# A change to a kernel

A Trainium2 kernel in Tile for eight cores. Each change is traced through the code before it is run; then its result is given, and at the end why.

## The inputs

From the reference program:

~~~python
kernel_name = 'mk_decoder_postln_d1_seqx_r8_2a934d'
~~~

The reference program's inputs, by name, type and shape, before any split over the cores:

~~~text
x: bfloat16 [2, 256, 512]
ctx_4096: bfloat16 [2, 512, 512]
L0_attn_Wq: bfloat16 [512, 512]
L0_attn_bq: bfloat16 [512]
L0_attn_Wk: bfloat16 [512, 512]
L0_attn_bk: bfloat16 [512]
L0_attn_Wv: bfloat16 [512, 512]
L0_attn_bv: bfloat16 [512]
L0_attn_Wo: bfloat16 [512, 512]
L0_attn_bo: bfloat16 [512]
L0_xattn_Wq_w: bfloat16 [512, 512]
L0_xattn_Wq_b: bfloat16 [512]
L0_xattn_Wk_w: bfloat16 [512, 512]
L0_xattn_Wk_b: bfloat16 [512]
L0_xattn_fn_w: bfloat16 [512]
L0_xattn_qn_w: bfloat16 [512]
L0_xattn_kn_w: bfloat16 [512]
L0_ffn_w_gate: bfloat16 [256, 512]
L0_ffn_s_wgate: bfloat16 [256]
L0_ffn_w_up: bfloat16 [256, 512]
L0_ffn_s_wup: bfloat16 [256]
L0_ffn_w_down: bfloat16 [512, 256]
L0_ffn_s_wdown: bfloat16 [512]
L0_ffn_inv_gate: bfloat16 [512]
L0_ffn_inv_up: bfloat16 [512]
L0_ffn_inv_inter: bfloat16 [256]
~~~

## The kernel

This version passes the check below.

~~~python
from concourse import mybir, bass, dve_ops
from concourse.libnrt import PhysicalAddress, logical_to_physical_core_id, get_dma_mask_from_physical
from concourse.kernels.custom_comms.operand import DstId, remote_transfer
ACT = mybir.ActivationFunctionType
OP = mybir.AluOpType
AX = mybir.AxisListType
BF = mybir.dt.bfloat16
F32 = mybir.dt.float32
H = mybir.dt.float16
G4 = ("core_b", "hbm")
THR = 64.0 ** 2
POOL = [mybir.EngineType.Pool]
def input_shard_spec():
    a = ("core_a",)
    return {
        "x": (a, None, None),
        "ctx_4096": (a, None, None),
        "L0_attn_Wq": (G4, None), "L0_attn_bq": (G4,),
        "L0_attn_Wk": (G4, None), "L0_attn_bk": (G4,),
        "L0_attn_Wv": (G4, None), "L0_attn_bv": (G4,),
    }
def kernel(tc, ins, outs):
    nc = tc.nc
    i = {k.replace("L0_", ""): v for k, v in ins.items()}
    with tc.sbuf_pool(name="sb", bufs=1) as sb, tc.psum_pool(name="ps", bufs=7) as ps, tc.manual_schedule():
        body(tc, nc, i, outs[0], sb, ps)
def body(tc, nc, i, out, sb, ps):
    PE, V, A, P, S = nc.tensor, nc.vector, nc.scalar, nc.gpsimd, nc.sync
    def T(shape, dt, name):
        return sb.tile(shape, dt, name=name)
    def bank(shape, dt, name):
        return ps.tile(shape, dt, name=name, tag="bank")
    def mm(o, l, r, a=False, z=False, pos=None):
        kw = {} if pos is None else {"tile_position": pos}
        PE.matmul(o, lhsT=l, rhs=r, start=a, stop=z, skip_group_check=True, **kw)
    def load(eng, name, shape, src, dt=BF):
        t = T(shape, dt, name)
        eng.dma_start(out=t[:], in_=src)
        return t
    def row(k):
        return i[k][:].unsqueeze(0)
    def tiles(k, n=128):
        return i[k].rearrange("(k p) d -> p k d", p=n)
    xt = T([128, 2, 512], BF, "xt")
    xv = i["x"][0].rearrange("(k p) d -> p k d", p=128)
    S.dma_start(out=xt[:, 0, :], in_=xv[:, 0, :])
    A.dma_start(out=xt[:, 1, :], in_=xv[:, 1, :])
    wq = load(S, "wq", [128, 512], i["attn_Wq"][:, :])
    A.preload_act_table_set("natural_log_exp_and_others")
    g = A.partition_id() % 4
    wk = load(S, "wk", [128, 512], i["attn_Wk"][:, :])
    wv = load(S, "wv", [128, 512], i["attn_Wv"][:, :])
    fnB = load(S, "fnB", [128, 512], row("xattn_fn_w").to_broadcast([128, 512]))
    co = load(A, "co", [128, 512], i["ctx_4096"][0][bass.ds(g * 128, 128), :])
    wk2 = load(S, "wk2", [128, 4, 512], tiles("xattn_Wk_w"))
    bkB = load(S, "bkB", [128, 512], row("xattn_Wk_b").to_broadcast([128, 512]))
    gs = S.partition_id() % 4
    xob = T([65, 512], BF, "xob")
    S.dma_start(out=xob[0:64, :], in_=i["x"][0][bass.ds(gs * 64, 64), :])
    S.dma_start(out=xob[64:65, :], in_=row("attn_bo"))
    wo = load(S, "wo", [128, 4, 512], tiles("attn_Wo"))
    wq2 = load(S, "wq2", [128, 4, 512], tiles("xattn_Wq_w"))
    bqB = load(S, "bqB", [128, 512], row("xattn_Wq_b").to_broadcast([128, 512]))
    cx = load(S, "cx", [128, 4, 512], i["ctx_4096"][0].rearrange("(k p) d -> p k d", p=128))
    wg = T([128, 2, 512], BF, "wg")
    wu = T([128, 2, 512], BF, "wu")
    wd = T([128, 4, 256], BF, "wd")
    invB = T([128, 2, 256], BF, "invB")
    iiB = T([128, 128], BF, "iiB")
    def late_loads():
        S.dma_start(out=wg[:], in_=tiles("ffn_w_gate"))
        S.dma_start(out=wu[:], in_=tiles("ffn_w_up"))
        for h in range(2):
            hs = slice(64 * h, 64 * h + 64)
            for n, k in enumerate(["ffn_inv_gate", "ffn_inv_up"]):
                S.dma_start(out=invB[hs, n, :], in_=row(k)[:, 256 * h:256 * h + 256].to_broadcast([64, 256]))
        S.dma_start(out=wd[:], in_=tiles("ffn_w_down"))
        for h in range(2):
            hs = slice(64 * h, 64 * h + 64)
            S.dma_start(out=iiB[hs, :], in_=row("ffn_inv_inter")[:, 128 * h:128 * h + 128].to_broadcast([64, 128]))
    idf = T([128, 128], F32, "idf")
    P.memset(idf[:], 0.0)
    P.affine_select(out=idf[:], in_=idf[:], pattern=[[-1, 128]], compare_op=OP.not_equal, fill=1.0, base=0, channel_multiplier=1)
    cm = T([128, 128], BF, "cm")
    P.memset(cm[:], 0.0)
    P.affine_select(out=cm[:], in_=cm[:], pattern=[[1, 128]], compare_op=OP.is_ge, fill=-1e30, base=0, channel_multiplier=-1)
    bqa = load(P, "bqa", [128, 1], i["attn_bq"][:].unsqueeze(1))
    bvB = load(P, "bvB", [128, 128], row("attn_bv").to_broadcast([128, 128]))
    vr = T([20, 128], BF, "vr")
    for n, k in enumerate(["xattn_fn_w", "xattn_qn_w", "xattn_kn_w", "ffn_s_wdown"]):
        P.dma_start(out=vr[4 * n:4 * n + 4, :], in_=i[k][:].rearrange("(c p) -> c p", p=128))
    warm = T([128, 512], BF, "warm")
    V.memset(warm[:], 0.0)
    onesh = T([128, 64], H, "onesh")
    V.memset(onesh[:], 1.0)
    idb = T([128, 128], BF, "idb")
    V.tensor_copy(out=idb[:], in_=idf[:])
    idh = T([128, 128], H, "idh")
    V.tensor_copy(out=idh[:], in_=idf[:])
    onesc = T([128, 1], H, "onesc")
    V.memset(onesc[:], 1.0)
    meanc = T([128, 1], BF, "meanc")
    V.memset(meanc[:], 1.0 / 512)
    onesp = T([128, 2, 32], H, "onesp")
    V.memset(onesp[:], 0.0)
    V.memset(onesp[:, 0, 0:16], 1.0)
    V.memset(onesp[:, 1, 16:32], 1.0)
    vpad = T([128, 2, 4, 2, 32], H, "vpad")
    V.memset(vpad[:], 0.0)
    eps6 = T([128, 1], F32, "eps6")
    V.memset(eps6[:], 1e-6)
    xi = T([128, 129], F32, "xi")
    V.memset(xi[:, 128:129], 127e-8)
    xs = T([128, 2, 257], F32, "xs")
    V.memset(xs[:, :, 256:257], 127e-8)
    lne6 = T([128, 1], F32, "lne6")
    V.memset(lne6[:], -13.815510557964274)
    eps5 = T([128, 1], F32, "eps5")
    V.memset(eps5[:], 1e-5)
    rb = T([128, 1], F32, "rb")
    V.memset(rb[:], 1536.0)
    one1 = T([128, 1], F32, "one1")
    V.memset(one1[:], 1.0)
    fm = T([128, 4, 2], H, "fm")
    V.memset(fm[:], 1.0)
    hm = T([128, 2], F32, "hm")
    idj = idf[:].rearrange("p (j e) -> p j e", j=4)
    V.tensor_reduce(out=hm[:, 0:1], in_=idj[:, :, 0:16], axis=AX.XY, op=OP.add)
    V.tensor_reduce(out=hm[:, 1:2], in_=idj[:, :, 16:32], axis=AX.XY, op=OP.add)
    bonf = T([128, 8], F32, "bonf")
    V.tensor_reduce(out=bonf[:], in_=idf[:].rearrange("p (h e) -> p h e", h=8), axis=AX.X, op=OP.add)
    V.tensor_scalar(out=hm[:], in0=hm[:], scalar1=0.25, scalar2=None, op0=OP.mult)
    evs = [T([128, 512], BF, f"ev{b}") for b in range(4)]
    for t in evs:
        V.memset(t[:].bitcast(F32), 0.0)
    KT = T([128, 4, 512], H, "KT")
    aT = T([128, 4, 64], H, "aT")
    R4 = T([128, 4, 3], F32, "R4")
    fin = T([128, 256], BF, "fin")
    idx = T([65, 64], BF, "idx")
    P.tensor_copy(out=idx[0:64, :], in_=idf[0:64, 0:64])
    P.memset(idx[64:65, :], 1.0)
    cof = T([128, 512], H, "cof")
    P.tensor_tensor(out=cof[:], in0=co[:], in1=fnB[:], op=OP.mult)
    for n, k in enumerate(["ffn_s_wgate", "ffn_s_wup"]):
        P.dma_start(out=vr[16 + 2 * n:18 + 2 * n, :], in_=i[k][:].rearrange("(c p) -> c p", p=128))
    with tc.collective(replica_groups=[list(range(8))], shared_outs=[KT[:], aT[:], R4[:], *[t[:] for t in evs]], sems=7) as cc:
        bones = T([128, 8], BF, "bones")
        busyb = ps.tile([128, 512], F32, name="busyb", bufs=1)
        def busy(n, cols=512):
            for _ in range(n):
                mm(busyb[:, 0:cols], warm[:, 0:128], warm[:, 0:cols], True, True)
        def trb(srcs, dt=BF):
            p = srcs[0].shape[0]
            t = bank([128, len(srcs), p], dt, "tr")
            for c, b in enumerate(srcs):
                PE.transpose(out=t[:, c, :], in_=b, identity=(idb if dt == BF else idh)[0:p, 0:p])
            return t
        def cols(src):
            return [src[:, c * 128:(c + 1) * 128] for c in range(src.shape[-1] // 128)]
        def ev(e, o, src):
            (e.tensor_copy if e is V else e.copy)(out=o, in_=src)
        def wtr(dst, src, kt, c, e):
            t = trb([src[:, k, c * 128:(c + 1) * 128] for k in range(kt)])
            ev(e, dst[:, c, :], t[:].rearrange("p k q -> p (k q)"))
        def wtr2(dst, src, c, e):
            t = trb([src[:, k, (c + m) * 128:(c + m + 1) * 128] for m in range(2) for k in range(2)], H)
            ev(e, dst[:, c:c + 2, :], t[:].rearrange("p (m k) q -> p m (k q)", m=2))
        def mask(s):
            mm(s[:, :, 0:128], idb[:], cm[:].unsqueeze(1).to_broadcast([128, 2, 128]), True, False)
        def rstd(name, src, eps, scale=1.0):
            t = T([128, src.shape[-1]], F32, name + "_l")
            A.activation(out=t[:], in_=src, func=ACT.Ln, bias=eps[:] if eps is not None else 0.0, scale=scale)
            r = T([128, src.shape[-1]], F32, name)
            A.activation(out=r[:], in_=t[:], func=ACT.Exp, scale=-0.5)
            return r
        def sumsq(src, acc, start):
            V.tensor_tensor_reduce(out=junk[:, 0:src.shape[-1]], in0=src, in1=src, scale=1.0 / 512, scalar=start, op0=OP.mult, op1=OP.add, accum_out=acc)
        def halves(o, src, op, s2=None, op2=OP.bypass, hh=range(2)):
            for h in hh:
                hs, ho = slice(64 * h, 64 * h + 64), slice(64 - 64 * h, 128 - 64 * h)
                V.tensor_scalar(out=o[hs, :], in0=src[hs, :], scalar1=src[ho, :], scalar2=s2[hs, :] if hasattr(s2, "shape") else s2, op0=op, op1=op2)
        junk = T([128, 512], F32, "junk")
        junk2 = T([128, 512], F32, "junk2")
        def gather(sem, dst_of, src_of):
            for arm in tc.SwitchCoreId(POOL, n=4 * 128):
                r = arm.logical % 8
                taken, trs = 0, []
                for d in range(4):
                    peer = arm.logical - r + (r // 4) * 4 + d
                    pa_ = PhysicalAddress.from_phys(logical_to_physical_core_id(peer, arm.node_id_4, trn_type="TRN2"))
                    free = get_dma_mask_from_physical(arm.pa.phys, pa_.phys) & ~taken
                    es = [e for e in range(16) if free >> e & 1][:4]
                    assert len(es) == 4 and pa_.rid == arm.pa.rid
                    m = sum(1 << e for e in es)
                    taken |= m
                    trs.append(remote_transfer(dst_ids=[DstId(rid=pa_.rid, pnc=pa_.pnc)], dma_engine_mask=m, remote_sem=sem.sem, src=src_of(d), dst=dst_of(r % 4)))
                cc.remote_dma_fused(trs)
        def half(t, c):
            return t[:, c % 2, (c // 2) * 64:(c // 2) * 64 + 64]
        sk, sa, sr, *se = cc.sems
        xs_ = T([65, 256], F32, "xs_")
        n = 256
        P.tensor_tensor(out=xs_[:, 0:n], in0=xob[:, 0:n], in1=xob[:, n:2 * n], op=OP.add)
        while n > 1:
            n //= 2
            P.tensor_tensor(out=xs_[:, 0:n], in0=xs_[:, 0:n], in1=xs_[:, n:2 * n], op=OP.add)
        P.tensor_scalar(out=xs_[:, 0:1], in0=xs_[:, 0:1], scalar1=-1.0 / 512, scalar2=None, op0=OP.mult)
        wqT, wkT, wvT = (T([128, 4, 128], BF, n) for n in ("wqT", "wkT", "wvT"))
        xT = T([128, 4, 256], BF, "xT")
        pT0 = T([128, 4, 2, 256], BF, "pT0")
        pT1 = T([128, 4, 2, 128], BF, "pT1")
        busy(4)
        tx0 = trb(cols(xt[:, 0, :]))
        ev(V, xT[:, :, 0:128], tx0[:])
        tx1 = trb(cols(xt[:, 1, :]))
        ev(A, xT[:, :, 128:256], tx1[:])
        tq = trb(cols(wq))
        ev(V, wqT[:], tq[:])
        bqf = T([128, 1], F32, "bqf")
        V.tensor_copy(out=bqf[:], in_=bqa[:])
        tk = trb(cols(wk))
        ev(A, wkT[:], tk[:])
        so = T([128, 1], F32, "so")
        R3 = T([128, 3], F32, "R3")
        A.activation(out=junk2[:], in_=co[:], func=ACT.Square, accum_out=so[:])
        busy(1, 256)
        pq = bank([128, 256], F32, "pq")
        for c in range(4):
            mm(pq[:], wqT[:, c, :], xT[:, c, :], c == 0, c == 3)
        pk = bank([128, 256], F32, "pk")
        for c in range(4):
            mm(pk[:], wkT[:, c, :], xT[:, c, :], c == 0, c == 3)
        tv = trb(cols(wv))
        qm = T([128, 2, 256], H, "qm")
        kT = T([128, 256], H, "kT")
        V.scalar_tensor_tensor(out=qm[:], in0=pq[:].unsqueeze(1).to_broadcast([128, 2, 256]), scalar=bqf[:], in1=hm[:].unsqueeze(2).to_broadcast([128, 2, 256]), op0=OP.add, op1=OP.mult)
        ev(A, kT[:], pk[:])
        lo = T([128, 1], F32, "lo")
        A.activation(out=lo[:], in_=so[:], func=ACT.Ln, bias=eps6[:], scale=1.0 / 512)
        A.activation(out=R3[:, 2:3], in_=lo[:], func=ACT.Exp, scale=0.5)
        A.activation(out=R3[:, 0:1], in_=lo[:], func=ACT.Exp, scale=-0.5)
        ev(V, wvT[:], tv[:])
        V.tensor_copy(out=bones[:], in_=bonf[:])
        sqk = T([128, 3, 256], BF, "sqk")
        V.tensor_tensor(out=sqk[:, 0, :], in0=kT[:], in1=kT[:], op=OP.mult)
        V.tensor_tensor(out=sqk[:, 1:3, :], in0=qm[:], in1=qm[:], op=OP.mult)
        sb0 = [bank([128, 2, 256], F32, f"s0{j}") for j in range(4)]
        for j in range(4):
            mask(sb0[j])
        for e in range(2):
            for j in range(4):
                mm(sb0[j][:, e, :], kT[32 * j:32 * j + 32, 0:128], qm[32 * j:32 * j + 32, e, :], False, True, (32 * j, 0))
        for j in range(4):
            A.activation(out=pT0[:, j], in_=sb0[j][:], func=ACT.Exp)
        wk2T = T([128, 4, 512], BF, "wk2T")
        woT = T([128, 4, 512], H, "woT")
        wq2T = T([128, 4, 512], H, "wq2T")
        coT = T([128, 4, 128], H, "coT")
        tco = trb(cols(cof), H)
        pvv = bank([128, 2, 128], F32, "pvv")
        for kt in range(2):
            for c in range(4):
                mm(pvv[:, kt, :], xT[:, c, kt * 128:(kt + 1) * 128], wvT[:, c, :], kt == 0 and c == 0, c == 3)
        pv5 = pvv[:].rearrange("p k (j e d) -> p k j e d", j=4, e=2)
        bv5 = bvB[:].rearrange("p (j e d) -> p j e d", j=4, e=2)
        ev(V, coT[:], tco[:])
        pn = bank([128, 4, 8], F32, "pn")
        for kt in range(2):
            mm(pn[:, kt, :], sqk[:, 0, 128 * kt:128 * kt + 128], bones[:], kt == 0, True)
        for kt in range(2):
            for e in range(2):
                mm(pn[:, 2 + kt, :], sqk[:, 1 + e, 128 * kt:128 * kt + 128], bones[:], False, e == 1)
        nb = T([128, 2], BF, "nb")
        V.tensor_reduce(out=nb[:], in_=pn[:].rearrange("p (u k) h -> p u (k h)", u=2), axis=AX.X, op=OP.max)
        for e in range(2):
            for kt in range(2):
                V.tensor_tensor(out=vpad[:, kt, :, e, e * 16:(e + 1) * 16], in0=pv5[:, kt, :, e, :], in1=bv5[:, :, e, :], op=OP.add)
        sb1 = [bank([128, 2, 128], F32, f"s1{j}") for j in range(4)]
        ptn = bank([1, 2, 128], BF, "ptn")
        for u in range(2):
            PE.transpose(out=ptn[:, u, :], in_=nb[:, u:u + 1], identity=idb[:])
        n2 = T([1, 2], F32, "n2")
        V.tensor_reduce(out=n2[:], in_=ptn[:], axis=AX.X, op=OP.max)
        flag = T([1, 1], mybir.dt.int32, "flag")
        V.tensor_scalar(out=flag[:], in0=n2[:, 0:1], scalar1=n2[:, 1:2], scalar2=THR, op0=OP.mult, op1=OP.is_gt)
        for js in ((0, 1), (2, 3)):
            for j in js:
                mask(sb1[j])
            for e in range(2):
                for j in js:
                    mm(sb1[j][:, e, :], kT[32 * j:32 * j + 32, 128:256], qm[32 * j:32 * j + 32, e, 128:256], False, True, (32 * j, 0))
        for j in range(4):
            A.activation(out=pT1[:, j], in_=sb1[j][:], func=ACT.Exp)
        pa = bank([128, 256], F32, "pa")
        pl = bank([128, 256], F32, "pl")
        def av(kt):
            for dst, lf in ((pl, lambda j, e: onesp[:, e, :]), (pa, lambda j, e: vpad[:, kt, j, e, :])):
                for e in range(2):
                    for j in range(4):
                        mm(dst[32 * j:32 * j + 32, kt * 128:256], lf(j, e), (pT1 if kt else pT0)[:, j, e, :], kt == 0 and e == 0, e == 1, (0, 32 * j))
        av(0)
        big = nc.values_load(flag[0:1, 0:1], engines=(mybir.EngineType.PE, mybir.EngineType.DVE, mybir.EngineType.Activation), min_val=0, max_val=1, skip_runtime_bounds_check_because="a comparison's result")
        selc = T([128, 4], F32, "selc")
        par = T([128, 2], F32, "par")
        with tc.If(big > 0):
            sel = T([128, 4, 128], BF, "sel")
            V.tensor_reduce(out=selc[:], in_=idf[:, 0:8].rearrange("p (j e) -> p j e", e=2), axis=AX.X, op=OP.add)
            V.tensor_copy(out=sel[:], in_=selc[:].unsqueeze(2).to_broadcast([128, 4, 128]))
            V.tensor_reduce(out=par[:], in_=idf[:, 0:8].rearrange("p (j e) -> p e j", e=2), axis=AX.X, op=OP.add)
            nm = T([128, 2, 256], BF, "nm")
            V.memset(nm[:], 0.0)
            mxb = T([128, 2, 8], BF, "mxb")
            for qt in range(2):
                n = 128 * (qt + 1)
                for j in range(4):
                    pm = bank([128, 2, 256], F32, "pm")
                    mm(pm[:, :, n - 128:n], cm[:], idb[:].unsqueeze(1).to_broadcast([128, 2, 128]), True, False)
                    for e in range(2):
                        mm(pm[:, e, 0:n], qm[32 * j:32 * j + 32, e, qt * 128:(qt + 1) * 128], kT[32 * j:32 * j + 32, 0:n], False, True, (32 * j, 0))
                    V.tensor_reduce(out=mxb[:, qt, 2 * j:2 * j + 2], in_=pm[:, :, 0:n], axis=AX.X, op=OP.max, negate=True)
                pmt = bank([8, 128], BF, "pmt")
                PE.transpose(out=pmt[:], in_=mxb[:, qt, :], identity=idb[:])
                for e in range(2):
                    V.tensor_scalar(out=nm[0:8, e, qt * 128:(qt + 1) * 128], in0=pmt[:], scalar1=par[0:8, e:e + 1], scalar2=None, op0=OP.mult)
            for kt in range(2):
                n = 256 - 128 * kt
                for j in range(4):
                    s = bank([128, 2, n], F32, "s")
                    mask(s)
                    mm(s[:], sel[:, j, :], nm[:, :, kt * 128:256], False, False)
                    mm(s[:], kT[32 * j:32 * j + 32, kt * 128:(kt + 1) * 128], qm[32 * j:32 * j + 32, :, kt * 128:256], False, True, (32 * j, 0))
                    A.activation(out=(pT1 if kt else pT0)[:, j], in_=s[:], func=ACT.Exp)
            av(0)
        av(1)
        lnl = T([128, 256], F32, "lnl")
        rl = T([128, 256], F32, "rl")
        mine = T([128, 4, 64], H, "mine")
        A.activation(out=lnl[:], in_=pl[:], func=ACT.Ln)
        A.activation(out=rl[:], in_=lnl[:], func=ACT.Exp, scale=-1.0)
        wtr(wk2T, wk2, 4, 0, V)
        V.tensor_tensor(out=mine[:].rearrange("p g t -> p (g t)"), in0=pa[:], in1=rl[:], op=OP.mult)
        gather(sa, lambda q: aT[:, q, :], lambda d: mine[:, d, :])
        cc.wait_inc(sa, 16, acquire=[aT[:]])
        wtr(wk2T, wk2, 4, 1, A)
        wtr(wk2T, wk2, 4, 2, V)
        wtr(wk2T, wk2, 4, 3, A)
        dgo = T([128, 128], H, "dgo")
        V.tensor_scalar(out=dgo[:], in0=idh[:], scalar1=R3[:, 2:3], scalar2=None, op0=OP.mult)
        epsk = T([128, 1], F32, "epsk")
        V.tensor_scalar(out=epsk[:], in0=so[:], scalar1=1e-6 / 512, scalar2=1e-12, op0=OP.mult, op1=OP.add)
        fn = T([128, 4, 512], H, "fn")
        f4 = T([128, 4], F32, "f4")
        def fn_v(k):
            V.tensor_tensor_reduce(out=fn[:, k, :], in0=cx[:, k, :], in1=fnB[:], scale=1.0, scalar=0.0, op0=OP.mult, op1=OP.add, accum_out=f4[:, k:k + 1])
        fn_v(0)
        wb = bank([128, 4], F32, "wb")
        for c in range(4):
            for k in range(4):
                mm(wb[:, c:c + 1], wo[:, k, c * 128:(c + 1) * 128], meanc[:], c == 0 and k == 0, k == 3)
        wbar = T([128, 4], F32, "wbar")
        V.tensor_scalar(out=wbar[:], in0=wb[:], scalar1=-1.0, scalar2=None, op0=OP.mult)
        def wctr(dst, src, c, w, e):
            t = trb([src[:, k, c * 128:(c + 1) * 128] for k in range(4)], src.dtype)
            f = t[:].rearrange("p k q -> p (k q)")
            if e is V:
                V.tensor_scalar(out=dst[:, c, :], in0=f, scalar1=w, scalar2=None, op0=OP.add)
            else:
                A.activation(out=dst[:, c, :], in_=f, func=ACT.Identity, bias=w)
        wctr(woT, wo, 0, wbar[:, 0:1], A)
        fn_v(1)
        xoc = T([65, 512], H, "xoc")
        V.tensor_scalar(out=xoc[:], in0=xob[:], scalar1=xs_[:, 0:1], scalar2=None, op0=OP.add)
        myk = T([128, 4, 128], H, "myk")
        for m in range(2):
            pk2 = bank([128, 2, 128], F32, f"pk2{m}")
            for u in range(2):
                f = slice(256 * m + 128 * u, 256 * m + 128 * u + 128)
                for c in range(4):
                    mm(pk2[:, u, :], wk2T[:, c, f], coT[:, c, :], u == 0 and c == 0, False)
                mm(pk2[:, u, :], bkB[:, f], dgo[:], False, True)
            ev((V, A)[m], myk[:, 2 * m:2 * m + 2, :], pk2[:])
        for arm in tc.SwitchCoreId(POOL, n=4 * 128):
            r = arm.logical % 8
            for o in (2, 3, 1):
                peer = arm.logical - r + (r // 4) * 4 + (r ^ o) % 4
                pa_ = PhysicalAddress.from_phys(logical_to_physical_core_id(peer, arm.node_id_4, trn_type="TRN2"))
                es = [e for e in range(16) if get_dma_mask_from_physical(arm.pa.phys, pa_.phys) >> e & 1]
                es = es[8 * (r % 2):8 * (r % 2) + 8]
                assert len(es) == 8 and pa_.rid == arm.pa.rid
                cc.remote_dma_fused([remote_transfer(dst_ids=[DstId(rid=pa_.rid, pnc=pa_.pnc)], dma_engine_mask=sum(1 << e for e in es), remote_sem=sk.sem, src=myk[:].rearrange("p c s -> p (c s)"), dst=KT[:, r % 4, :])])
            P.tensor_copy(out=KT[:, r % 4, :], in_=myk[:].rearrange("p c s -> p (c s)"))
        cc.wait_inc(sk, 24, acquire=[KT[:]])
        wctr(woT, wo, 1, wbar[:, 1:2], V)
        wctr(woT, wo, 2, wbar[:, 2:3], A)
        wctr(woT, wo, 3, wbar[:, 3:4], V)
        sqk2 = T([128, 4, 128], BF, "sqk2")
        V.tensor_tensor(out=sqk2[:], in0=myk[:], in1=myk[:], op=OP.mult)
        pv = trb([vr[:]])
        wtr(wq2T, wq2, 4, 0, A)
        po = bank([128, 256], F32, "po")
        wds = T([128, 4, 256], H, "wds")
        wgs = T([128, 2, 512], H, "wgs")
        wus = T([128, 2, 512], H, "wus")
        vc = T([128, 20], F32, "vc")
        qk = T([128, 4], F32, "qk")
        def wds_p(k):
            P.tensor_scalar(out=wds[:, k, :], in0=wd[:, k, :], scalar1=vc[:, 12 + k:13 + k], scalar2=None, op0=OP.mult)
        for c in range(4):
            for h in range(2):
                mm(po[64 * h:64 * h + 64, :], aT[:, c, :], woT[:, c, 256 * h:256 * h + 256], c == 0, False, (0, 64 * h))
        V.tensor_copy(out=vc[:], in_=pv[:, 0, :])
        V.scalar_tensor_tensor(out=qk[:], in0=vc[:, 4:8], scalar=512.0 ** -0.5, in1=vc[:, 8:12], op0=OP.mult, op1=OP.mult)
        for h in range(2):
            mm(po[64 * h:64 * h + 64, :], idx[:], xoc[:, 256 * h:256 * h + 256], False, True, (0, 64 * h))
        wtr(wq2T, wq2, 4, 1, A)
        prk = bank([128, 1], F32, "prk")
        for f in range(4):
            mm(prk[:], sqk2[:, f, :], onesc[:], f == 0, f == 3)
        lk = T([128, 1], F32, "lk")
        A.activation(out=lk[:], in_=prk[:], func=ACT.Ln, bias=epsk[:], scale=1.0 / 512)
        A.activation(out=R3[:, 1:2], in_=lk[:], func=ACT.Exp, scale=-0.5)
        gather(sr, lambda q: R4[:, q, :], lambda d: R3[:])
        cc.wait_inc(sr, 16, acquire=[R4[:]])
        P.memset(wg[0:1, 0, 0:1], 0.0)
        late_loads()
        xo = T([128, 256], H, "xo")
        V.tensor_copy(out=xo[:], in_=po[:])
        ss1 = T([128, 1], F32, "ss1")
        sumsq(xo[:], ss1[:], 0.5e-5)
        t1 = trb(cols(xo), H)
        x1T = T([128, 2, 128], H, "x1T")
        V.tensor_copy(out=x1T[:], in_=t1[:])
        v1 = T([128, 1], F32, "v1")
        halves(v1, ss1, OP.add)
        wtr(wq2T, wq2, 4, 2, V)
        wtr(wq2T, wq2, 4, 3, V)
        l1 = T([128, 1], F32, "l1")
        r1 = T([128, 1], F32, "r1")
        sd1 = T([128, 1], F32, "sd1")
        epsq = T([128, 1], F32, "epsq")
        A.activation(out=l1[:], in_=v1[:], func=ACT.Ln)
        A.activation(out=sd1[:], in_=l1[:], func=ACT.Exp, scale=0.5)
        A.activation(out=epsq[:], in_=l1[:], func=ACT.Exp, bias=lne6[:])
        A.activation(out=r1[:], in_=l1[:], func=ACT.Exp, scale=-0.5)
        dgq = T([128, 64], H, "dgq")
        V.tensor_scalar(out=dgq[:], in0=idh[:, 0:64], scalar1=sd1[:], scalar2=None, op0=OP.mult)
        x1 = T([128, 256], H, "x1")
        A.activation(out=x1[:], in_=xo[:], func=ACT.Copy, scale=r1[:])
        pq2 = bank([128, 4, 64], F32, "pq2")
        dgc = T([128, 4, 128], H, "dgc")
        P.tensor_tensor(out=dgc[:, 0:2, :], in0=idh[:].unsqueeze(1).to_broadcast([128, 2, 128]), in1=R4[:, 0:2, 1:2].to_broadcast([128, 2, 128]), op=OP.mult)
        for q in (2, 3):
            V.tensor_scalar(out=dgc[:, q, :], in0=idh[:], scalar1=R4[:, q, 1:2], scalar2=None, op0=OP.mult)
        wgT = T([128, 4, 256], H, "wgT")
        wuT = T([128, 4, 256], H, "wuT")
        for c in range(4):
            for f in range(4):
                mm(pq2[:, f, :], wq2T[:, c, f * 128:(f + 1) * 128], half(x1T, c), c == 0 and f == 0, False)
        for f in range(4):
            mm(pq2[:, f, :], bqB[:, f * 128:(f + 1) * 128], dgq[:], False, True)
        busy(2)
        prb = bank([128, 256], F32, "prb")
        for h in range(2):
            mm(prb[64 * h:64 * h + 64, :], onesh[:], dgc[:, 2 * h:2 * h + 2, :].rearrange("p q s -> p (q s)"), True, True, (0, 64 * h))
        rkB = T([128, 256], F32, "rkB")
        q2 = T([128, 4, 64], H, "q2")
        q2s = T([128, 4, 64], H, "q2s")
        V.tensor_tensor(out=q2[:], in0=pq2[:], in1=qk[:].unsqueeze(2).to_broadcast([128, 4, 64]), op=OP.mult)
        A.activation(out=q2s[:], in_=pq2[:], func=ACT.Square)
        A.copy(out=rkB[:], in_=prb[:])
        pS = bank([128, 2, 128], F32, "pS")
        KT4 = KT[:].rearrange("p g (c s) -> p g c s", c=4)
        for c in range(4):
            for h in range(2):
                mm(pS[64 * h:64 * h + 64], q2[:, c, :], KT4[:, 2 * h:2 * h + 2, c, :], c == 0, c == 3, (0, 64 * h))
        prq = bank([128, 1], F32, "prq")
        for c in range(4):
            for h in range(2):
                mm(prq[64 * h:64 * h + 64, :], q2s[:, c, :], onesc[:], c == 0, c == 3, (0, 64 * h))
        fn_v(2)
        Ss = T([128, 256], F32, "Ss")
        mx = T([128, 1], F32, "mx")
        V.tensor_tensor_reduce(out=Ss[:], in0=pS[:].rearrange("p a b -> p (a b)"), in1=rkB[:], scale=1.0, scalar=-3e38, op0=OP.mult, op1=OP.max, accum_out=mx[:])
        busy(2)
        rq = rstd("rq", prq[:], epsq, 1.0 / 512)
        for k in range(2):
            P.tensor_scalar(out=wgs[:, k, :], in0=wg[:, k, :], scalar1=vc[:, 16 + k:17 + k], scalar2=None, op0=OP.mult)
        wds_p(0)
        mn = T([128, 1], F32, "mn")
        V.tensor_scalar(out=mn[:], in0=mx[:], scalar1=-1.0, scalar2=None, op0=OP.mult)
        nbias = T([128, 1], F32, "nbias")
        halves(nbias, mn, OP.min, rq, OP.mult)
        p2 = T([128, 256], H, "p2")
        A.activation(out=p2[:], in_=Ss[:], func=ACT.Exp, bias=nbias[:], scale=rq[:])
        busy(4)
        fn_v(3)
        V.tensor_scalar(out=fm[:, :, 0], in0=f4[:], scalar1=1.0 / 512, scalar2=None, op0=OP.mult)
        V.tensor_copy(out=fm[:, :, 1], in_=R4[:, :, 2])
        t2 = trb(cols(p2), H)
        p2T = T([128, 2, 128], H, "p2T")
        V.tensor_tensor(out=p2T[:].rearrange("p j (h t) -> p j h t", h=2), in0=t2[:].rearrange("p j (h t) -> p j h t", h=2), in1=R4[:, :, 0:1].rearrange("p (h j) o -> p j h o", h=2).to_broadcast([128, 2, 2, 64]), op=OP.mult)
        for k in range(2):
            A.activation(out=wus[:, k, :], in_=wu[:, k, :], func=ACT.Copy, scale=vc[:, 18 + k:19 + k])
        pA = bank([128, 256], F32, "pA")
        pL = bank([128, 2], F32, "pL")
        for c in range(4):
            for h in range(2):
                mm(pL[64 * h:64 * h + 64, :], half(p2T, c), fm[:, c, :], c == 0, c == 3, (0, 64 * h))
        for c in range(4):
            for h in range(2):
                mm(pA[64 * h:64 * h + 64, :], half(p2T, c), fn[:, c, 256 * h:256 * h + 256], c == 0, c == 3, (0, 64 * h))
        rl2 = T([128, 1], F32, "rl2")
        V.reciprocal(out=rl2[:], in_=pL[:, 1:2])
        nm2 = T([128, 1], F32, "nm2")
        V.scalar_tensor_tensor(out=nm2[:], in0=pL[:, 0:1], scalar=-1.0, in1=rl2[:], op0=OP.mult, op1=OP.mult)
        b2 = T([128, 1], F32, "b2")
        A.activation(out=b2[:], in_=nm2[:], func=ACT.Square)
        A.activation(out=b2[:], in_=b2[:], func=ACT.Identity, scale=-1.0, bias=eps5[:])
        y2 = T([128, 256], H, "y2")
        V.scalar_tensor_tensor(out=y2[:], in0=pA[:], scalar=rl2[:], in1=x1[:], op0=OP.mult, op1=OP.add)
        ss2 = T([128, 1], F32, "ss2")
        sumsq(y2[:], ss2[:], 0.0)
        v2 = T([128, 1], F32, "v2")
        halves(v2, ss2, OP.add)
        wtr2(wuT, wus, 0, A)
        busy(3)
        busy(1)
        r2 = rstd("r2", v2[:], b2)
        x2 = T([128, 256], BF, "x2")
        V.tensor_scalar(out=x2[:], in0=y2[:], scalar1=nm2[:], scalar2=r2[:], op0=OP.add, op1=OP.mult)
        am = T([128, 2], F32, "am")
        V.tensor_tensor(out=xs[:, 0, 0:256], in0=x2[:], in1=invB[:, 0, :], op=OP.mult)
        P.tensor_tensor(out=xs[:, 1, 0:256], in0=x2[:], in1=invB[:, 1, :], op=OP.mult)
        for u in range(2):
            V.tensor_reduce(out=am[:, u:u + 1], in_=xs[:, u, :], axis=AX.X, op=OP.max, apply_absolute_value=True)
        for k in range(1, 4):
            wds_p(k)
        wdT = T([128, 2, 512], H, "wdT")
        wtr2(wuT, wus, 2, A)
        wtr2(wgT, wgs, 0, A)
        wtr2(wgT, wgs, 2, A)
        busy(3)
        busy(2)
        sc = T([128, 2], F32, "sc")
        rc = T([128, 2], F32, "rc")
        qh = T([128, 2, 256], H, "qh")
        qT = T([128, 2, 2, 128], BF, "qT")
        nsc = T([128, 1], F32, "nsc")
        scc = T([128, 1], F32, "scc")
        def scale_(u, hh=range(2)):
            halves(sc[:, u:u + 1], am[:, u:u + 1], OP.max, 1.0 / 127, OP.mult, hh)
        def rnd(u):
            V.tensor_scalar(out=qh[:, u, :], in0=xs[:, u, 0:256], scalar1=rc[:, u:u + 1], scalar2=1536.0, op0=OP.mult, op1=OP.add)
        def clip(u):
            V.tensor_scalar(out=qh[:, u, :], in0=qh[:, u, :], scalar1=1536.0, scalar2=127.0, op0=OP.subtract, op1=OP.min)
        pg = bank([128, 128], F32, "pg")
        pu = bank([128, 128], F32, "pu")
        def gemm(u, w, pp):
            for c in range(4):
                for h in range(2):
                    mm(pp[64 * h:64 * h + 64, :], half(qT[:, u], c), w[:, c, 128 * h:128 * h + 128], c == 0, c == 3, (0, 64 * h))
        def flip(u):
            return trb([qh[:, u, j * 128:(j + 1) * 128] for j in range(2)], H)
        def floor_(u, t):
            V.tensor_scalar(out=qT[:, u], in0=t[:], scalar1=-127.0, scalar2=None, op0=OP.max)
        gt = T([128, 128], F32, "gt")
        ex = T([128, 128], F32, "ex")
        scale_(0)
        scale_(1, [0])
        V.reciprocal(out=rc[:, 0:1], in_=sc[:, 0:1])
        scale_(1, [1])
        rnd(0)
        V.reciprocal(out=rc[:, 1:2], in_=sc[:, 1:2])
        clip(0)
        t30 = flip(0)
        busy(1)
        rnd(1)
        clip(1)
        t31 = flip(1)
        floor_(0, t30)
        V.tensor_scalar(out=nsc[:], in0=sc[:, 0:1], scalar1=-1.0, scalar2=None, op0=OP.mult)
        V.tensor_tensor(out=scc[:], in0=sc[:, 0:1], in1=sc[:, 1:2], op=OP.mult)
        gemm(0, wgT, pg)
        A.activation(out=ex[:], in_=pg[:], func=ACT.Exp, scale=nsc[:])
        floor_(1, t31)
        V.tensor_scalar(out=gt[:], in0=pg[:], scalar1=scc[:], scalar2=None, op0=OP.mult)
        gemm(1, wuT, pu)
        A.activation(out=ex[:], in_=ex[:], func=ACT.Ln, bias=one1[:])
        A.activation(out=ex[:], in_=ex[:], func=ACT.Exp, scale=-1.0)
        wdb = bank([128, 2], F32, "wdb")
        for c in range(2):
            for k in range(4):
                mm(wdb[:, c:c + 1], wds[:, k, c * 128:(c + 1) * 128], meanc[:], c == 0 and k == 0, k == 3)
        wdm = T([128, 2], F32, "wdm")
        A.activation(out=wdm[:], in_=wdb[:], func=ACT.Copy, scale=-1.0)
        ut = T([128, 128], F32, "ut")
        V.tensor_tensor(out=ut[:], in0=pu[:], in1=gt[:], op=OP.mult)
        wctr(wdT, wds, 0, wdm[:, 0:1], A)
        wctr(wdT, wds, 1, wdm[:, 1:2], A)
        busy(3)
        it = T([128, 128], BF, "it")
        V.custom_op(dve_ops.TENSOR_MUL_SAT, out=it[:], in0=ut[:], in1=ex[:], s0=10.0, s1=-10.0)
        V.tensor_tensor(out=xi[:, 0:128], in0=it[:], in1=iiB[:], op=OP.mult)
        ai = T([128, 1], F32, "ai")
        V.tensor_reduce(out=ai[:], in_=xi[:], axis=AX.X, op=OP.max, apply_absolute_value=True)
        busy(2)
        si = T([128, 1], F32, "si")
        halves(si, ai, OP.max, 1.0 / 127, OP.mult)
        ri = T([128, 1], F32, "ri")
        V.reciprocal(out=ri[:], in_=si[:])
        qi = T([128, 128], H, "qi")
        V.tensor_scalar(out=qi[:], in0=xi[:, 0:128], scalar1=ri[:], scalar2=1536.0, op0=OP.mult, op1=OP.add)
        V.tensor_scalar(out=qi[:], in0=qi[:], scalar1=1536.0, scalar2=127.0, op0=OP.subtract, op1=OP.min)
        t4 = trb([qi[:]], H)
        qiT = T([128, 2, 64], BF, "qiT")
        V.tensor_scalar(out=qiT[:], in0=t4[:, 0, :].rearrange("p (h t) -> p h t", h=2), scalar1=-127.0, scalar2=None, op0=OP.max)
        pd = bank([128, 256], F32, "pd")
        for c in range(2):
            for h in range(2):
                mm(pd[64 * h:64 * h + 64, :], qiT[:, c, :], wdT[:, c, 256 * h:256 * h + 256], c == 0, c == 1, (0, 64 * h))
        y3 = T([128, 256], H, "y3")
        V.scalar_tensor_tensor(out=y3[:], in0=pd[:], scalar=si[:], in1=x2[:], op0=OP.mult, op1=OP.add)
        ss3 = T([128, 1], F32, "ss3")
        sumsq(y3[:], ss3[:], 0.5e-5)
        v3 = T([128, 1], F32, "v3")
        halves(v3, ss3, OP.add)
        r3 = rstd("r3", v3[:], None)
        V.tensor_scalar(out=fin[:], in0=y3[:], scalar1=r3[:], scalar2=None, op0=OP.mult)
        for arm in tc.SwitchCoreId(POOL, n=4 * 128):
            r = arm.logical % 8
            dst = PhysicalAddress.from_phys(logical_to_physical_core_id(arm.logical - r, arm.node_id_4, trn_type="TRN2"))
            es = [e for e in range(16) if get_dma_mask_from_physical(arm.pa.phys, dst.phys) >> e & 1]
            assert dst.rid == arm.pa.rid
            n = len(es) // 2
            p0 = 64 * (r % 2)
            cc.remote_dma_fused([
                remote_transfer(dst_ids=[DstId(rid=dst.rid, pnc=dst.pnc)], dma_engine_mask=sum(1 << e for e in es[h * n:h * n + n]), remote_sem=se[r // 2].sem,
                                src=fin[64 * h:64 * h + 64, :], dst=evs[r // 2][p0:p0 + 64, 256 * h:256 * h + 256])
                for h in range(2)])
            if r == 0:
                for b in range(4):
                    cc.wait_inc(se[b], 2 * (16, 8)[b // 2], acquire=[evs[b][:]])
        for b, t in enumerate(evs):
            (S, A)[b % 2].dma_start(out=out[b // 2, 128 * (b % 2):128 * (b % 2) + 128, :], in_=t[:])
~~~

## The check

Each version is built for the chip and then run in the instruction-level simulator with its race detector on. The run must end, and the outputs must be finite and agree with the reference within bounds. A version can fail by a data race, a semaphore race, a deadlock, NaN or inf, wrong values, a read of memory that it has not written, or a refusal by the build. The simulator fills memory that was never written with NaN and refuses most reads of bytes that still belong to an earlier tile. Tile gives a tile its slot at its first write; tiles of one tag take their slots in the order in which the code first writes them, while other ready work may be reordered; a deadlock over slots is found when the kernel is built.

## Change 1, to the kernel above

~~~diff
--- before.py
+++ after.py
@@ -248,9 +248,8 @@
         sb0 = [bank([128, 2, 256], F32, f"s0{j}") for j in range(4)]
         for j in range(4):
             mask(sb0[j])
-        for e in range(2):
-            for j in range(4):
-                mm(sb0[j][:, e, :], kT[32 * j:32 * j + 32, 0:128], qm[32 * j:32 * j + 32, e, :], False, True, (32 * j, 0))
+        for j in range(4):
+            mm(sb0[j][:], kT[32 * j:32 * j + 32, 0:128], qm[32 * j:32 * j + 32, :, :], False, True, (32 * j, 0))
         for j in range(4):
             A.activation(out=pT0[:, j], in_=sb0[j][:], func=ACT.Exp)
         wk2T = T([128, 4, 512], BF, "wk2T")
@@ -287,9 +286,8 @@
         for js in ((0, 1), (2, 3)):
             for j in js:
                 mask(sb1[j])
-            for e in range(2):
-                for j in js:
-                    mm(sb1[j][:, e, :], kT[32 * j:32 * j + 32, 128:256], qm[32 * j:32 * j + 32, e, 128:256], False, True, (32 * j, 0))
+            for j in js:
+                mm(sb1[j][:], kT[32 * j:32 * j + 32, 128:256], qm[32 * j:32 * j + 32, :, 128:256], False, True, (32 * j, 0))
         for j in range(4):
             A.activation(out=pT1[:, j], in_=sb1[j][:], func=ACT.Exp)
         pa = bank([128, 256], F32, "pa")
@@ -300,6 +298,10 @@
                     for j in range(4):
                         mm(dst[32 * j:32 * j + 32, kt * 128:256], lf(j, e), (pT1 if kt else pT0)[:, j, e, :], kt == 0 and e == 0, e == 1, (0, 32 * j))
         av(0)
+        wb = bank([128, 4], F32, "wb")
+        for c in range(4):
+            for k in range(4):
+                mm(wb[:, c:c + 1], wo[:, k, c * 128:(c + 1) * 128], meanc[:], c == 0 and k == 0, k == 3)
         big = nc.values_load(flag[0:1, 0:1], engines=(mybir.EngineType.PE, mybir.EngineType.DVE, mybir.EngineType.Activation), min_val=0, max_val=1, skip_runtime_bounds_check_because="a comparison's result")
         selc = T([128, 4], F32, "selc")
         par = T([128, 2], F32, "par")
@@ -353,11 +355,6 @@
         f4 = T([128, 4], F32, "f4")
         def fn_v(k):
             V.tensor_tensor_reduce(out=fn[:, k, :], in0=cx[:, k, :], in1=fnB[:], scale=1.0, scalar=0.0, op0=OP.mult, op1=OP.add, accum_out=f4[:, k:k + 1])
-        fn_v(0)
-        wb = bank([128, 4], F32, "wb")
-        for c in range(4):
-            for k in range(4):
-                mm(wb[:, c:c + 1], wo[:, k, c * 128:(c + 1) * 128], meanc[:], c == 0 and k == 0, k == 3)
         wbar = T([128, 4], F32, "wbar")
         V.tensor_scalar(out=wbar[:], in0=wb[:], scalar1=-1.0, scalar2=None, op0=OP.mult)
         def wctr(dst, src, c, w, e):
@@ -368,9 +365,9 @@
             else:
                 A.activation(out=dst[:, c, :], in_=f, func=ACT.Identity, bias=w)
         wctr(woT, wo, 0, wbar[:, 0:1], A)
-        fn_v(1)
         xoc = T([65, 512], H, "xoc")
         V.tensor_scalar(out=xoc[:], in0=xob[:], scalar1=xs_[:, 0:1], scalar2=None, op0=OP.add)
+        fn_v(0)
         myk = T([128, 4, 128], H, "myk")
         for m in range(2):
             pk2 = bank([128, 2, 128], F32, f"pk2{m}")
@@ -391,6 +388,7 @@
                 cc.remote_dma_fused([remote_transfer(dst_ids=[DstId(rid=pa_.rid, pnc=pa_.pnc)], dma_engine_mask=sum(1 << e for e in es), remote_sem=sk.sem, src=myk[:].rearrange("p c s -> p (c s)"), dst=KT[:, r % 4, :])])
             P.tensor_copy(out=KT[:, r % 4, :], in_=myk[:].rearrange("p c s -> p (c s)"))
         cc.wait_inc(sk, 24, acquire=[KT[:]])
+        fn_v(1)
         wctr(woT, wo, 1, wbar[:, 1:2], V)
         wctr(woT, wo, 2, wbar[:, 2:3], A)
         wctr(woT, wo, 3, wbar[:, 3:4], V)
~~~

### Trace

1. Hunks in order.
 - Hunk 1: eight score matmuls into `sb0[j]` become four, each writing `[128, 2, 256]` F32.
 - Hunk 2: within each pair `js`, the two per-`e` matmuls into `sb1[j]` become one of `[128, 2, 128]`.
 - Hunk 3: `wb`, tag "bank", and its 16 matmuls are now traced after `av(0)`, before `values_load` and `tc.If`.
 - Hunk 4: the old `wb` block and `fn_v(0)` leave their place.
 - Hunk 5: `fn_v(1)` leaves; `fn_v(0)` comes after `xoc`.
 - Hunk 6: `fn_v(1)` comes after `cc.wait_inc(sk, 24, ...)`.

2. Is the merged `sb0` matmul legal? The output is 2·256·4 = 2048 bytes per partition, one bank, 512 columns. The Trainium skill's PSUM page allows one bank and 512 fp32 columns per matmul, so it sits exactly at the limit. The moving side `qm[32j:32j+32, :, :]` is `[32, 2, 256]`, 512 columns of fp16, and the stationary side is `[32, 128]`. Row position 32j matches the start partition of both. Legal.

3. Does accumulation survive? `mask(sb0[j])` starts with columns 0:128 of both `e` halves, one matmul with `start` True. The bank's bits are cleared, then set on columns 0..127 and 256..383. The merged matmul has `start` False: it adds on those and overwrites 128..255 and 384..511, element by element. The old pair of matmuls did this to each half. For j=0, j=1, j=2 and j=3 the banks differ, so every element receives the same products. No value changes.

4. Could row tiles now collide in one bank? Row tile j writes only `sb0[j]`; neighbours j and j+1 write different banks. The full-height mask precedes each, as before: mask order 0,1,2,3, then tiles 0,1,2,3. TensorE matmuls start and complete in program order, by the TensorE page. No bank gains a second row tile.

5. For `sb1`, pair (0,1) runs mask 0, mask 1, matmul 0, matmul 1; pair (2,3) likewise. Output 2·128 columns matches `qm[..., :, 128:256]`, shape `[32, 2, 128]`. The mask covers all 256 columns, so all of them accumulate. Readers `pT1[:, j]` are unchanged.

6. Operands of the moved `wb`: `wo` is loaded by the S queue near the top, `meanc` is set by a V memset before the collective block, both BF. Both exist under those names before hunk 3. Only c=0,k=0 has `start`; column 1 at k=0 finds a clear bit and overwrites, then adds for k=1..3; column 3 ends at k=3. No other group enters that bank.

7. Does the longer life of `wb` exhaust the seven slots? At its first write, the earlier tiles `pvv`, `pn`, `ptn` and `sb1[0..3]` have their last readers already traced: the `vpad` adds, `nb`, `n2`, and the four Exps. Even with all four `sb1` still unread, 4 + `pl` + `pa` + `wb` = 7. None of those readers needs anything PE does later. It fits.

8. Inside the If, `pa`, `pl` and `wb` stay live, leaving four slots. Each `pm` is consumed by a V reduce, `pmt` by two V scalars, each `s` by an Exp; one is needed at a time. The branch traces 10 + 8 = 18 bank tiles while `pa` and `pl` live on, so reuse cannot be a strict ring. No cycle.

9. After the If: four `wk2T` transposes plus `pa`, `pl`, `wb` make seven. The next tile, the `woT` transpose, takes the slot of one already read: `wtr(wk2T, wk2, 4, 0, V)` is read before `mine`, and `mine` frees `pa`. V reaches `wbar` without needing that `woT` tile. No circular wait.

10. Does `wb` cross the If safely? Its write lies before, its read `wbar` after; the branch never names it. `pl` and `pa` cross the same boundary. `values_load` waits for `flag`, whose producers precede on V and PE.

11. `fn_v` moves: `fn`, `f4`, `cx` and `fnB` exist by then. f4 columns 0 and 1 are written before `fm` reads `f4`, which follows `fn_v(3)`; the `pA` matmuls read `fn` later still. `sk` still reaches 24 from three sends of 8 engines. If V did pause at that wait, `myk` is already evacuated before it, so the peers' sends do not depend on `fn_v(1)`. The inside of `wait_inc` is not printed, but no increment moves.

12. Forecast: no fault found. The riskiest new access is `wb` held across the branch; seven "bank" slots against three live tiles plus one in use closes it. The merged 512-column write is closed by the exact 2048-byte bank. The version should pass.

Verdict before the run: it passes the check (chance of passing: 90 in 100).

### Result

The version deadlocked.

~~~text
concourse.bass_interp.DeadlockException: Deadlock detected!
Tile pm_425 (needed by I-417, BassTileConditionalBlock from kernel.py::308) is waiting for a slot of tag 'bank' of pool 'ps' (bufs=7); only 3 of that tag's slots are held (by pa_375, pl_376, wb_393), but this control-flow block can't start until as many are free as its body uses.
If the tiles on a line above must be live at the same time, raise bufs= for their tag or give some of them another tag.
Core 0, ins I-529, InstMatmult from kernel.py::35 deadlocked waiting for instruction I-497, InstActivation from kernel.py::335 to complete in instruction I-529
Core 0, ins I-529, InstMatmult from kernel.py::35 deadlocked waiting for instruction I-518, InstMatmult from kernel.py::35 to start in instruction I-529
Core 0, ins I-529, InstMatmult from kernel.py::35 deadlocked waiting for instruction I-519, InstMatmult from kernel.py::35 to start in instruction I-529
Core 0, ins I-529, InstMatmult from kernel.py::35 deadlocked waiting for instruction I-417, BassTileConditionalBlock from kernel.py::308 to start in instruction I-529
Core 0, ins I-530, InstMatmult from kernel.py::35 deadlocked waiting for instruction I-502, InstActivation from kernel.py::335 to complete in instruction I-530
Core 0, ins I-530, InstMatmult from kernel.py::35 deadlocked waiting for instruction I-519, InstMatmult from kernels/t
~~~

## Trying a fix

The message says the block of the `tc.If` cannot start: `pm_425` needs a slot of tag "bank", `pa_375`, `pl_376` and `wb_393` hold three of seven, and four free slots are fewer than its body uses. The block must find all its slots free at its start, so step 8's one tile at a time does not apply. The kernel before the change passed with only `pa` and `pl` held across, five free; the body therefore likely needs exactly five. Hunk 3 put `wb`'s first write before the branch but left its only reader, `wbar`, behind it, so `wb` cannot be released first. The message is cut after I-530. A repair can release `wb` before the branch. Moving `wbar` up does so and keeps the early matmuls; an eighth slot would exceed PSUM's eight banks beside `busyb`.

~~~diff
--- before.py
+++ after.py
@@ -303,4 +303,6 @@
             for k in range(4):
                 mm(wb[:, c:c + 1], wo[:, k, c * 128:(c + 1) * 128], meanc[:], c == 0 and k == 0, k == 3)
+        wbar = T([128, 4], F32, "wbar")
+        V.tensor_scalar(out=wbar[:], in0=wb[:], scalar1=-1.0, scalar2=None, op0=OP.mult)
         big = nc.values_load(flag[0:1, 0:1], engines=(mybir.EngineType.PE, mybir.EngineType.DVE, mybir.EngineType.Activation), min_val=0, max_val=1, skip_runtime_bounds_check_because="a comparison's result")
         selc = T([128, 4], F32, "selc")
@@ -356,6 +358,4 @@
         def fn_v(k):
             V.tensor_tensor_reduce(out=fn[:, k, :], in0=cx[:, k, :], in1=fnB[:], scale=1.0, scalar=0.0, op0=OP.mult, op1=OP.add, accum_out=f4[:, k:k + 1])
-        wbar = T([128, 4], F32, "wbar")
-        V.tensor_scalar(out=wbar[:], in0=wb[:], scalar1=-1.0, scalar2=None, op0=OP.mult)
         def wctr(dst, src, c, w, e):
             t = trb([src[:, k, c * 128:(c + 1) * 128] for k in range(4)], src.dtype)
~~~

With `wbar` traced before the branch, `wb` is released there and only `pa` and `pl` cross, leaving five slots as in the passing kernel. V now waits for the `wb` matmuls before the branch, but those need only `wo`, `meanc` and a slot freed by earlier readers, so no cycle arises. `wbar` is an SBUF tile that the branch never touches. The merged score matmuls keep the same products; a fault hidden there remains a small risk. Chance of passing: 93 in 100.

The patched version passed the check.

The pass confirms that releasing `wb` before the branch is enough; it was not run on a chip. The patch cures the fault and keeps the early `wb` matmuls, the merged score matmuls and the `fn_v` moves. It gives up a little freedom: V now reads `wb` before its branch work, so that work follows the `wb` matmuls. No run tested the merged matmuls or the `fn_v` moves alone. The code shows no other `bank` tile that needs mending.

## Why change 1 failed

Tile schedules everything inside an If as a discrete unit, and by the message that unit waits for all the slots its body uses. Before change 1, `wb` was first written after the block, so only `pa` and `pl` crossed it. A pass with 7 − 2 = 5 free and a refusal with 4 free put the body's need at 5 free slots.

On a chip. The build stops while the instructions are being ordered, so no program exists and nothing reaches a chip.

The trace in hindsight. Step 8 went wrong: "one is needed at a time" and "No cycle". It correctly left four slots, then assumed the branch takes them one by one as straight-line code would, without checking that a Tile `If` is a discrete unit whose slots must be free before it starts. It had counted 18 bank tiles in the body and used them only to argue about reuse. The exact need of 5 follows only with the message, but the lost slot was visible beforehand. Step 10 asked only whether the data crosses safely, and step 12 closed the risk with "three live tiles plus one in use".

Step 9's count after the If decides nothing for the failing version, because the block before it never starts. The findings on the merged score matmuls were not contradicted; the patched version keeps them.

To carry over. When a PSUM tile's first write moves ahead of a `tc.If` and its last read stays behind, subtract every tile of that tag held across the block from `bufs=` and compare the rest with what the whole body reserves at its start, not with one tile at a time.
